# First gathered row tile of the expert phase split into three parts over three PSUM banks, with its semaphores, and a reordering of Pool waits before the gathers

A Trainium2 kernel in raw Bass, reviewed for correctness before it was run.

## The reference

~~~python
import numpy as np
import jax
import jax.numpy as jnp
def _softmax(x, axis=-1):
    return jax.nn.softmax(x, axis=axis)
def _gelu(x):
    return jax.nn.gelu(x, approximate=True)
def _silu(x):
    return jax.nn.silu(x)
def _sigmoid(x):
    return jax.nn.sigmoid(x)
def _layernorm(x, axis=-1, eps=1e-05):
    m = jnp.mean(x, axis=axis, keepdims=True)
    v = jnp.var(x, axis=axis, keepdims=True)
    return (x - m) / jnp.sqrt(v + eps)
def _scatter_add(tgt, idx, src, axis=0):
    return tgt.at[idx].add(src)
def _segment_sum(src, seg, n):
    return jax.ops.segment_sum(src, seg, n)
kernel_name = 'mk_prb_d1_jaxref_r8_7a434a'
def setup_inputs(seed: int=0):
    np.random.seed(seed)
    _w = jnp.asarray
    def _L0_attn_setup():
        import jax, jax.numpy as jnp
        import numpy as np
        B, N, D = (8, 128, 512)
        H = 8
        HEAD_DIM = D // H
        E = HEAD_DIM // H
        key = jax.random.key(seed)
        ks = jax.random.split(key, 7)
        s = 0.02
        return {'x': jax.random.normal(ks[0], (B, N, D), dtype=jnp.float32), 'Wqk_w': jax.random.normal(ks[1], (2 * HEAD_DIM, D), dtype=jnp.float32) * s, 'Wqk_b': jnp.zeros((2 * HEAD_DIM,), dtype=jnp.float32), 'Wv_w': jax.random.normal(ks[2], (HEAD_DIM, D), dtype=jnp.float32) * s, 'Wv_b': jnp.zeros((HEAD_DIM,), dtype=jnp.float32), 'Wo_w': jax.random.normal(ks[3], (D, HEAD_DIM), dtype=jnp.float32) * s, 'Wo_b': jnp.zeros((D,), dtype=jnp.float32)}
    _L0_attn_in = _L0_attn_setup()
    def _L0_ffn_setup():
        import jax, jax.numpy as jnp
        import numpy as np
        TOP_K = 2
        key = jax.random.key(seed)
        k0, k1, k2 = jax.random.split(key, 3)
        B, S, D, H, E = (4, 256, 512, 512, 8)
        sc = 1.0 / np.sqrt(D).astype(np.float32)
        x = jax.random.normal(k0, (B, S, D), dtype=jnp.float32)
        W_gate = jax.random.normal(k1, (D, E), dtype=jnp.float32) * sc
        b_gate = jnp.zeros((E,), dtype=jnp.float32)
        W_e = jax.random.normal(k2, (E, D, H), dtype=jnp.float32) * sc
        b_e = jnp.zeros((E, H), dtype=jnp.float32)
        return {'x': x, 'W_gate': W_gate, 'b_gate': b_gate, 'W_e': W_e, 'b_e': b_e}
    _L0_ffn_in = _L0_ffn_setup()
    _d = {'L0_attn_x': _L0_attn_in['x'], 'L0_attn_Wqk_w': _L0_attn_in['Wqk_w'], 'L0_attn_Wqk_b': _L0_attn_in['Wqk_b'], 'L0_attn_Wv_w': _L0_attn_in['Wv_w'], 'L0_attn_Wv_b': _L0_attn_in['Wv_b'], 'L0_attn_Wo_w': _L0_attn_in['Wo_w'], 'L0_attn_Wo_b': _L0_attn_in['Wo_b'], 'L0_ffn_W_gate': _L0_ffn_in['W_gate'], 'L0_ffn_b_gate': _L0_ffn_in['b_gate'], 'L0_ffn_W_e': _L0_ffn_in['W_e'], 'L0_ffn_b_e': _L0_ffn_in['b_e']}
    _x0 = _d['L0_attn_x']
    _d['L0_attn_x'] = jax.random.normal(jax.random.fold_in(jax.random.key(seed), 1), (4, 512, 512), dtype=_x0.dtype)
    del _x0
    return _d
def reference(L0_attn_x, L0_attn_Wqk_w, L0_attn_Wqk_b, L0_attn_Wv_w, L0_attn_Wv_b, L0_attn_Wo_w, L0_attn_Wo_b, L0_ffn_W_gate, L0_ffn_b_gate, L0_ffn_W_e, L0_ffn_b_e):
    def _L0_attn_ref(x, Wqk_w, Wqk_b, Wv_w, Wv_b, Wo_w, Wo_b):
        import jax, jax.numpy as jnp
        import numpy as np
        B, N, D = (8, 128, 512)
        H = 8
        HEAD_DIM = D // H
        E = HEAD_DIM // H
        b, n, _ = x.shape
        qk = (x @ Wqk_w.T + Wqk_b).reshape(b, n, H, E, 2)
        q = jnp.transpose(qk[..., 0], (0, 2, 1, 3))
        k = jnp.transpose(qk[..., 1], (0, 2, 1, 3))
        v = (x @ Wv_w.T + Wv_b).reshape(b, n, H, E)
        v = jnp.transpose(v, (0, 2, 1, 3))
        scores = jnp.einsum('bhqd,bhkd->bhqk', q, k)
        attn = jax.nn.softmax(scores, axis=-1) / jnp.asarray(HEAD_DIM ** 0.5, x.dtype)
        out = jnp.einsum('bhsl,bhlv->bhsv', attn, v)
        out = jnp.transpose(out, (0, 2, 1, 3)).reshape(b, n, H * E)
        return out @ Wo_w.T + Wo_b
    def _L0_ffn_ref(x, W_gate, b_gate, W_e, b_e):
        import jax, jax.numpy as jnp
        import numpy as np
        TOP_K = 2
        logits = x @ W_gate + b_gate
        _, top_idx = jax.lax.top_k(logits, TOP_K)
        y_all = jax.nn.relu(jnp.einsum('bsd,edh->bseh', x, W_e) + b_e)
        y = jnp.take_along_axis(y_all, top_idx[..., None], axis=2)
        return y.mean(axis=2)
    x = L0_attn_x
    xn = _layernorm(x, axis=-1)
    x = x + _L0_attn_ref(xn, L0_attn_Wqk_w, L0_attn_Wqk_b, L0_attn_Wv_w, L0_attn_Wv_b, L0_attn_Wo_w, L0_attn_Wo_b) + _L0_ffn_ref(xn, L0_ffn_W_gate, L0_ffn_b_gate, L0_ffn_W_e, L0_ffn_b_e)
    return x
_drawn_inputs = setup_inputs
def setup_inputs(seed=0):
    import zlib
    import numpy as np
    out = dict(_drawn_inputs(seed))
    spreads = {'L0_attn_Wqk_b': (0.0, 0.8),
     'L0_attn_Wv_b': (0.0, 0.8),
     'L0_attn_Wo_b': (0.0, 0.1),
     'L0_ffn_b_gate': (0.0, 0.1),
     'L0_ffn_b_e': (0.0, 0.1)}
    factors = {'L0_attn_Wqk_w': 8.0, 'L0_attn_Wv_w': 8.0, 'L0_attn_Wo_w': 8.0}
    for name, (base, spread) in spreads.items():
        noise = np.random.default_rng([zlib.crc32(name.encode()), seed]).standard_normal(out[name].shape)
        drawn = base * np.exp(spread * noise) if base else spread * noise
        out[name] = jnp.asarray(drawn.astype(out[name].dtype))
    for name, factor in factors.items():
        out[name] = (out[name] * factor).astype(out[name].dtype)
    return out
~~~

## The kernel before

This version passed the check below.

Parts that the change does not touch are left out, as marked.

~~~python
from contextlib import ExitStack
import concourse.bass as bass
from concourse import mybir
F32 = mybir.dt.float32
F32R = mybir.dt.float32r
BF16 = mybir.dt.bfloat16
F16 = mybir.dt.float16
I32 = mybir.dt.int32
U32 = mybir.dt.uint32
ALU = mybir.AluOpType
ACT = mybir.ActivationFunctionType
AX = mybir.AxisListType
P = 128
B, N, D = 4, 512, 512
T = B * N
NT = T // P
KC = D // P
H, HE = 8, 8
HD = H * HE
G = 2
HG = H // G
NE, F = 8, 512
QT = N // P
NS = (2 * T + NE * (P - 1)) // P
NSE = NS + NS % 2
NF = 8
NC = 2 * NT
EPS = 1e-5
BY_128 = 1.5 * 2.0 ** 30
VC = HE + 1
V0 = 2 * HD
GC = V0 + H * VC
PW = GC + NE
RI = 6
RW = 5
RING = 3
GROUPS = ((0, 2), (2, 4), (4, 6), (6, 8), (8, 12), (12, 16))
RX = 14
XF = 12
LATE = 4
NW = 2 * LATE
SCALES_AT = {0: 4, 2: 5}
SPLIT_STEP = dict(zip((5, 7, 9, 11, 13, 15), range(NW - 2)))
W_STEP = {0: 0, 1: 1, 3: 2, 5: 3, 7: 4, 9: 5, 11: 6, 12: 7}
LATE_STEP = {13: (LATE,), 14: (LATE + 1,), 15: (LATE + 2, LATE + 3)}
TOPS_AT = {8: (0,), **{i: (2 * i - 17, 2 * i - 16) for i in range(9, NT)}}
AFTER = NE - 1
K_LAY, Q_LAY = (0, 1, 1, 1), (0, 2, 0, 2)
FREE_0, FREE_1 = NT, 2 * NT
SCORES_AT = 5, 21
FIRST_UNIT_AT = NS - 2
assert SCORES_AT[0] + H * QT // 2 <= SCORES_AT[1] and SCORES_AT[1] + H * QT // 2 <= FIRST_UNIT_AT
TURNED_AT = {(0, 1): ("max", 1, 1), (0, 5): ("k", 3, 0), (0, 7): ("q", 3, 0), (1, 0): ("max", 2, 0), (1, 1): ("k", 3, 1), (1, 4): ("q", 3, 1), (2, 1): ("max", 2, 1), (2, 7): ("max", 3, 0), (3, 3): ("max", 3, 1)}
OUT_AT = (("o", 1), ("turn", 3), ("out", 5), ("out", 5), ("out", 7), ("out", 7))
LAST_OUT_AT = (("o", 2), ("turn", 3), ("out", 4), ("out", 4), ("out", 6), ("out", 7))
TURNS_AT = {18: ("k", 1), 20: ("q", 1), 32: ("k", 2), 34: ("q", 2)}
SCORES_IN = (0, 0, 2, 2, 2, 2, 1, 2, 1, 2, 1, 0, 1, 1, 2, 1, 2, 0, 2, 0, 1, 2, 0, 2, 1, 1, 1, 1, 2, 0, 1, 1, 1, 2, 2, 0, 2, 1, 2, 2, 2, 1, 1, 1, 0, 2, 0, 2, 1, 2, 1, 2, 0, 0, 0, 0, 0, 0, 0, 0, 0, 0, 0, 0)
FREE_AT = {e: (2 * T + (e + 1) * (P - 1)) // P for e in (3, 4, 5)}
BY_ROWS = [(b, g) for b in range(B - 1) for g in range(G) if (b, g) != (2, 1)]
def attention_and_experts(nc, x, wqk, bqk, wv, bv, wo, bo, wg, bg, we, be, out):
    x_rows = x.rearrange("b n d -> (b n) d")
    out_rows = out.rearrange("b n d -> (b n) d")
    xn_dram = nc.dram_tensor("xn_rows", (T, D), F32).ap()
    y_dram = nc.dram_tensor("expert_rows", (NS * P, F), F32).ap()
    ctx = ExitStack()
    with ctx:
        def sb(name, shape, dt, where=ctx):
            return where.enter_context(nc.sbuf_tensor(name, shape, dt))
        def sem(name):
            return ctx.enter_context(nc.semaphore(name))
# ... lines 71 to 162 left out
        ps_l = ctx.enter_context(nc.psum_tensor("ps_l", [P, 4, 512], F32))
        ps_r = ctx.enter_context(nc.psum_tensor("ps_r", [P, RING, 512], F32))
        ps_o = ctx.enter_context(nc.psum_tensor("ps_o", [P, 512], F32))
# ... lines 166 to 194 left out
        w_in = [sem(f"w_in{s}") for s in range(RW)]
        late_in = [sem(f"late_in{s}") for s in range(NE - LATE)]
        w_hi_made = sem("w_hi_made")
        w_lo_made = sem("w_lo_made")
        bias_e_in = [sem(f"bias_e_in{k}") for k in range(2)]
        mask_ready = sem("mask_ready")
        ramp_ready = sem("ramp_ready")
        counted = sem("counted")
        experts_known = sem("experts_known")
        hot_ready = sem("hot_ready")
        pairs_ready = sem("pairs_ready")
        values_hot = sem("values_hot")
        tokens_found = sem("tokens_found")
        gather_ready = sem("gather_ready")
        rows_in = [sem(f"rows_in{s}") for s in range(RI)]
        rows_turned = sem("rows_turned")
        rows_hi = sem("rows_hi")
        rows_lo = sem("rows_lo")
        half_turned = sem("half_turned")
        half_hi = sem("half_hi")
        half_lo = sem("half_lo")
        y_made = sem("y_made")
        y_biased = sem("y_biased")
        y_done = sem("y_done")
        y_out = [sem(f"y_out{s}") for s in range(4)]
        k_laid = [sem(f"k_laid{b}") for b in range(B)]
        q_laid = [sem(f"q_laid{b}") for b in range(B)]
        misc_filled = sem("misc_filled")
        freed_by_act = sem("freed_by_act")
        freed_by_dve = sem("freed_by_dve")
        scores_ready = sem("scores_ready")
        max_laid = sem("max_laid")
        max_moved = sem("max_moved")
        logits_ready = sem("logits_ready")
        exp_done = sem("exp_done")
        pv_done = sem("pv_done")
        values_wide = sem("values_wide")
        o_kept = sem("o_kept")
        o_laid = sem("o_laid")
# ... lines 234 to 254 left out
        def tile_jobs(n):
# ... lines 256 to 258 left out
            return {14: [("max", 0, 0)], 22: [("max", 0, 1)], 30: [("max", 1, 0)],
                    FIRST_UNIT_AT: [("first", 0, j) for j in range(HG)]}.get(n, [])
        def batch_scores(b, first, count):
            return [("score", b, HG * (a // (HG * QT)) + a % HG, a // HG % QT) for a in range(first, first + count)]
        def tile_scores(n):
# ... lines 264 to 285 left out
        TAIL = ("o", 0), ("o", 1), ("turn", 0), ("out", 0), ("turn", 1), ("out", 1), ("out", 2), ("out", 3), ("out", 4)
        LAST = 2 * HG * B - 1
# ... lines 288 to 300 left out
        KEPT = ("k", "q", "max", "turn", "first")
        score_no = {item: n for n, item in enumerate(item for item in ring if item[0] == "score")}
        misc_no = {item: n for n, item in enumerate(item for item in ring if item[0] != "score")}
        act_no = {item: n for n, item in enumerate(item for item in ring if item[0] in KEPT)}
        dve_no = {item: n for n, item in enumerate(item for item in ring if item[0] not in KEPT)}
        group_scores = {(b, g): [item for item in ring if item[0] == "score" and item[1] == b and item[2] // HG == g] for b in range(B) for g in range(G)}
        def ring_bank(item):
            return ps_r[:, in_bank[item], :] if in_bank[item] < RING else ps_o[:]
        def wait_kept(eng, item):
            if item[0] in KEPT:
                eng.wait_ge(freed_by_act, act_no[item] + 1)
            else:
                eng.wait_ge(freed_by_dve, dve_no[item] + 1)
        def wait_bank(eng, item):
            for other in user_before[item]:
                wait_kept(eng, other)
        def wait_moved(eng, b, g):
            eng.wait_ge(max_moved, 16 * 2 * QT * (G * b + g + 1))
        def wait_filled(eng, job):
            eng.wait_ge(misc_filled, misc_no[job] + 1)
        def wait_tail(eng, kind, part):
            eng.wait_ge(misc_filled, len(misc_no) + TAIL.index((kind, part)) + 1)
        first_half_2 = ps_r[:, in_bank[ring[0]], 0:D // 2]
        def logit_pair(half):
            return (ps_t, ps_y)[half]
        def last_sums(part):
            return (ps_o[:], ps_r[:, RING - 1, :])[part]
        def tail_bank(i):
            return (ps_l[:, 2, :], ps_r[:, 2, :], ps_o[:], ps_l[:, 3, :], ps_r[:, 0, :])[i]
        def v_columns(ap):
            return ap[:, :, V0:GC].rearrange("p c (h e) -> p c h e", e=VC)
        ramp_ps, lower_ps = ps_t[:, 0, 0:NSE], ps_t[:, 0, NE * NE:2 * NE * NE].rearrange("p (e f) -> p e f", e=NE)
        pairs_ps, tokens_ps = ps_t[:, 0, P:2 * P], ps_t[:, 0, 3 * P + 2 * NC:3 * P + 3 * NC]
        ramp_pairs = pairs_ps.bitcast(F16).rearrange("p (c k) -> p c k", k=2)
        token_pairs = tokens_ps[:, 0:NC // 2].bitcast(F16).rearrange("p (j k) -> p j k", k=2)
        place = ps_t[:, 0, 2 * P:2 * P + NT * NE].rearrange("p (i e) -> p i e", e=NE)
        slot_f = ps_t[:, 0, 3 * P:3 * P + NC].rearrange("p (r i) -> p r i", r=2)
        assert NSE <= NE * NE and 2 * NE * NE <= P and NT * NE <= P and T <= 2 ** 11 and (NT - 2) % 2 == 0
        slot_t = ps_t[:, 0, 3 * P + NC:3 * P + 2 * NC].rearrange("p (r i) -> p r i", r=2)
        wp_ps = ps_r[:, 0:2, :].rearrange("p a (c n) -> p (a c) n", c=2)[:, :, 0:3 * HD]
        def x_buf(i):
            at = i % RX
# ... lines 343 to 358 left out
        def norm_group(i):
            return [first <= i < end for first, end in GROUPS].index(True)
        def lay_out(eng, step, steps, b, which):
            s, first, hi_at, lo_at, laid = ((0, 0.0, (2, 10), 18, q_laid[b]) if which == "q" else
                                            (1, 1.0, (2, 18), 10, k_laid[b]))
            exact = proj[:, QT * b:QT * (b + 1), 0:2 * HD].rearrange("p i (h e s) -> p i h e s", e=HE, s=2)[:, :, :, :, s]
            heads = lay[(Q_LAY if which == "q" else K_LAY)[b]][:].rearrange("p i (h c) -> p i h c", c=32)
            for at in hi_at:
                eng.tensor_copy(heads[:, :, :, at:at + HE].bitcast(F32R), exact).then_inc(step, 1)
            eng.memset(heads[:, :, :, 0:2], first).then_inc(step, 1)
            steps[0] += 3
            eng.wait_ge(step, steps[0])
            eng.tensor_tensor(heads[:, :, :, lo_at:lo_at + HE], exact, heads[:, :, :, hi_at[0]:hi_at[0] + HE],
                              ALU.subtract).then_inc(laid, 1)
        block = ctx.enter_context(nc.Block())
        @block.sync
        def _(sp):
# ... lines 376 to 405 left out
            load_bias_e(0)
            sp.wait_ge(rows_turned, 2)
            load_bias_e(1)
            def move_max(b, g):
# ... lines 410 to 418 left out
            MOVES_AT = {15: (0, 0), 23: (0, 1), 31: (1, 0)}
            ACC_AT = {FREE_AT[3] - 1: range(0, 7), FREE_AT[4] - 1: range(7, 15), FREE_AT[5] - 1: range(15, NT)}
# ... lines 421 to 427 left out
            def store(i):
# ... lines 429 to 432 left out
                else:
                    for part in range(2):
                        sp.wait_ge(last_made, part + 1)
                        cs = query_halves[part]
                        sp.dma_start(out_rows[i * P:(i + 1) * P, cs], res[:, i % 4, cs]).then_inc(res_out[i % 4], 16)
                    return
                sp.dma_start(out_rows[i * P:(i + 1) * P, :], res[:, i % 4, :]).then_inc(res_out[i % 4], 16)
# ... lines 440 to 446 left out
        def _(pool):
            steps = [0]
            def link(ins):
                steps[0] += 1
                ins.then_inc(pool_step, 1)
                pool.wait_ge(pool_step, steps[0])
            link(pool.memset(ident[:], 0.0))
            pool.affine_select(out=ident[:], in_=ident[:], compare_op=ALU.not_equal, fill=1.0, base=0,
# ... lines 455 to 470 left out
            def pool_scales(g):
# ... lines 472 to 480 left out
                pool.tensor_tensor(small[:, 6, ts], mean, s, ALU.mult).then_inc(norm_ready, 1)
                pool.tensor_scalar(small[:, 5, ts], s, -1.0, None, ALU.mult).then_inc(norm_ready, 1)
            def low_half(c):
                e, half = divmod(c, 2)
# ... lines 485 to 487 left out
                pool.tensor_tensor(w_split[:, e, 1, cs, :], w_split[:, e, 1, cs, :].bitcast(F32), w_split[:, e, 0, cs, :].bitcast(F32),
                                   ALU.subtract).then_inc(w_lo_made, 1)
            for w in (wp_hi, wp_lo):
                pool.memset(v_columns(w[:])[:, :, :, HE].bitcast(F32), 0.0).then_inc(sums_ready, 1)
# ... lines 492 to 496 left out
            pool_scales(2)
            pool_scales(3)
            pool.wait_ge(wo_in, 16)
            pool.tensor_copy(weight_buf(2).rearrange("p (c r k) -> p c r k", c=KC, r=2),
                             weight_buf(3)[:, 0:KC * HD].rearrange("p (c k) -> p c k", c=KC).unsqueeze(2).to_broadcast([P, KC, 2, HD])).then_inc(wo_doubled, 1)
            pool.wait_ge(consts_ready, 6)
            pool.tensor_copy(ramp_2[:], ramp[:].unsqueeze(2).to_broadcast([P, P, 2])).then_inc(pairs_ready, 1)
            pool.tensor_copy(token_2[:], token_i[:]).then_inc(pairs_ready, 1)
            for c in range(NW - 1):
                if c in SCALES_AT:
                    pool_scales(SCALES_AT[c])
                low_half(c)
            pool.wait_ge(projected, NT)
            pool.wait_ge(proj_kept, NT)
            pool.wait_ge(ramp_ready, 4)
            link(pool.memset(lay_0[:], 0.0))
            lay_out(pool, pool_step, steps, 0, "k")
            low_half(NW - 1)
            wait_filled(pool, ("k", 0, 1))
            lay_out(pool, pool_step, steps, 0, "q")
            for s in range(4):
                pool.wait_ge(xn_out[s], 16 * NT // 4)
            pool.wait_ge(xn_made, NT)
            pool.wait_ge(gather_ready, 1)
            def gather(n):
                if n >= RI:
                    pool.wait_ge(rows_turned, n - RI + 1)
                pool.indirect_dma_start(row_in[:, n % RI, :], None, xn_dram,
                                        bass.IndirectOffsetOnAxis(ap=gather_i[:, n:n + 1], axis=0)).then_inc(rows_in[n % RI], 16)
            for n in range(RI):
                if n == 3:
                    pool.wait_ge(experts_known, 1)
                    pool.wait_ge(gather_ready, 2)
                gather(n)
            pool.wait_ge(half_bias, 1)
            def widen(b):
                tiles = slice(QT * b, QT * (b + 1))
                heads = proj[:, tiles, V0:GC].rearrange("p i (g j e) -> p i g j e", g=G, e=VC)
                pool.tensor_copy(first_values(b)[:, :, 0:VC], heads[:, 0, 0]).then_inc(values_wide, 1)
                pool.tensor_copy(second_values(b)[:, :, :, VC:2 * VC], heads[:, :, 1]).then_inc(values_wide, 1)
            for n in range(NS):
                if n == 10:
# ... lines 539 to 585 left out
        def _(act):
# ... lines 587 to 597 left out
            act.dma_start(bias_row[:, GC:PW], one(bg)).then_inc(biases_in, 16)
            act.dma_start(weight_buf(3)[:, 0:KC * HD], wo.rearrange("(p c) k -> p (c k)", c=KC)).then_inc(wo_in, 16)
            def split_w(c):
                e, half = divmod(c, 2)
# ... lines 602 to 605 left out
                act.activation(w_split[:, e, 0, 2 * half:2 * half + 2, :], w_split[:, e, 1, 2 * half:2 * half + 2, :].bitcast(F32),
                               ACT.Copy).then_inc(w_hi_made, 1)
            def hi(i):
                act.wait_ge(turned, i + 1)
                if i >= 2:
                    act.wait_ge(projected, i - 1)
                act.activation(t_hi[:, i % 2, :], ps_t[:, i % 2, :], ACT.Copy).then_inc(hi_made, 1)
            def projection_halves():
                act.wait_ge(weights_turned, 1)
                act.activation(wp_hi[:, :, 0:V0], wp_ps[:, :, 0:V0], ACT.Copy).then_inc(weights_split, 1)
                act.activation(v_columns(wp_hi[:])[:, :, :, 0:HE], wp_ps[:, :, V0:3 * HD].rearrange("p c (h e) -> p c h e", e=HE),
                               ACT.Copy).then_inc(weights_split, 1)
            for i in range(NT):
                act.wait_ge(norm_ready, 2 * (norm_group(i) + 1))
# ... lines 620 to 627 left out
                if i == 1:
                    act.wait_ge(gate_turned, 1)
                    act.activation(wp_hi[:, :, GC:PW], gate_t, ACT.Copy).then_inc(weights_split, 1)
                if i >= 1:
                    hi(i - 1)
                if i == 1:
                    act.wait_ge(bias_spread, 1)
                    act.activation(bias_p[:], bias_ps, ACT.Copy).then_inc(bias_kept, 1)
                if i == 2:
                    act.dma_start(bias_o[:], row(bo)).then_inc(bias_o_in, 16)
                if i in SPLIT_STEP:
                    split_w(SPLIT_STEP[i])
            hi(NT - 1)
            act.wait_ge(consts_ready, 6)
            act.wait_ge(lo_made, NT - 1)
            act.wait_ge(pairs_ready, 2)
            act.activation(ramp_ps, ramp[:, 0:NSE], ACT.Copy).then_inc(ramp_ready, 1)
            act.activation(pairs_ps, ramp_2[:].rearrange("p c k -> p (c k)").bitcast(F32), ACT.Copy).then_inc(ramp_ready, 1)
            act.activation(tokens_ps[:, 0:NC // 2], token_2[:].rearrange("p r i -> p (r i)").bitcast(F32), ACT.Copy).then_inc(ramp_ready, 1)
            act.activation(lower_ps, lower[:], ACT.Copy).then_inc(ramp_ready, 1)
            for c in range(NW - 2, NW):
                split_w(c)
            act.wait_ge(bias_o_in, 16)
            act.activation(bias_o[:], bias_o[:], ACT.Copy, scale=0.5).then_inc(half_bias, 1)
            act.wait_ge(wo_turned, 1)
            act.activation(by_columns(wo_hi), wo_ps, ACT.Copy).then_inc(wo_split, 1)
            for c in range(NW, NW + 4):
                split_w(c)
            def rows_high(n):
                if n == 0:
                    act.wait_ge(half_turned, 1)
                    act.activation(t_hi[:, 0, 0:D // 2], ps_t[:, 0, 0:D // 2], ACT.Copy).then_inc(half_hi, 1)
                    act.wait_ge(rows_turned, 1)
                    act.activation(t_hi[:, 0, D // 2:D], first_half_2, ACT.Copy).then_inc(rows_hi, 1)
                    return
                act.wait_ge(rows_turned, n + 1)
                if n >= 2:
                    act.wait_ge(y_made, n - 1)
                act.activation(t_hi[:, n % 2, :], ps_t[:, n % 2, :], ACT.Copy).then_inc(rows_hi, 1)
            def relu(n):
                act.wait_ge(y_biased, n + 1)
                act.activation(row_mid[:, n % 4, :], row_mid[:, n % 4, :], ACT.Relu, scale=0.5).then_inc(y_relu, 1)
            def keep(kind, b, g):
                job = (kind, b, g)
                wait_filled(act, job)
                if kind == "first":
                    act.wait_ge(y_made, FREE_1)
                    act.activation(probs[:, 0, g, :], ring_bank(job), ACT.Exp).then_inc(freed_by_act, 1)
                    return
                if kind == "k":
                    if b == 2:
                        act.wait_ge(y_made, FREE_1)
# ... lines 680 to 682 left out
                elif kind == "max":
                    if b >= 1:
                        wait_moved(act, b - 1, g)
                    act.activation(max_rows[:, g, :], ring_bank(job)[0:2 * QT * HG, 0:P], ACT.Copy).then_inc(freed_by_act, 1)
                    return
                else:
                    if b >= 1:
                        wait_filled(act, ("out", b - 1, QT - 1))
                    dst = o_t[:]
                act.activation(dst, ring_bank(job), ACT.Copy).then_inc(freed_by_act, 1)
            def exponentials(n, half):
                act.wait_ge(logits_ready, 2 * n + half - 1)
# ... lines 695 to 698 left out
                for cs in query_halves if (n, half) == (LAST, 1) else [slice(0, N)]:
                    act.activation(probs[:, n % 2, 2 * half:2 * half + 2, cs], logit_pair(half)[:, :, cs], ACT.Exp).then_inc(exp_done, 1)
            for job in ring[0:4]:
                keep(*job)
# ... lines 703 to 717 left out
            def keep_o(units):
                act.wait_ge(pv_done, units)
                b = (units - 1) // (2 * HG)
                if b >= 1:
                    wait_filled(act, ("o", b - 1, 0))
                act.activation(o_sum[:, 0, :], ps_o[:], ACT.Copy).then_inc(o_kept, 1)
            for b in range(B):
                for u in range(2 * HG):
# ... lines 726 to 735 left out
            for part in range(2):
                act.wait_ge(pv_done, LAST + 1 + part)
                act.activation(o_sum[:, 1, query_halves[part]], last_sums(part)[:, query_halves[part]], ACT.Copy).then_inc(o_kept, 1)
            wait_filled(act, ("out", B - 2, QT - 1))
            for part in range(2):
                wait_tail(act, "turn", part)
                act.activation(o_t[:, query_halves[part]], ps_y[:, part, query_halves[part]], ACT.Copy).then_inc(o_kept, 1)
            act.wait_ge(res_out[(NT - 1) % 4], 16 * ((NT - 1) // 4))
            for part in range(2):
                cs = query_halves[part]
                wait_tail(act, "out", QT - 1 + part)
                act.activation(res[:, (NT - 1) % 4, cs], tail_bank(QT - 1 + part)[:, cs], ACT.Copy).then_inc(last_made, 1)
        @block.vector
        def _(dve):
            steps = [0]
            def link(ins):
                steps[0] += 1
                ins.then_inc(dve_step, 1)
                dve.wait_ge(dve_step, steps[0])
            def moments(i):
                x_landed(dve, i)
# ... lines 757 to 759 left out
            def variance(g):
                ts = slice(*GROUPS[g])
                dve.wait_ge(dve_step, steps[0])
                dve.tensor_scalar(ps_o[:, ts], mv[:, ts, 1], EPS, None, ALU.add).then_inc(var_ready, 1)
            ENDS = {end - 1 for first, end in GROUPS[2:]}
            def later_moments(i):
# ... lines 766 to 781 left out
            def low(i):
# ... lines 783 to 785 left out
                dve.tensor_tensor(t_lo[:, i % 2, :], ps_t[:, i % 2, :], t_hi[:, i % 2, :].bitcast(F32),
                                  ALU.subtract).then_inc(lo_made, 1)
            def keep_proj(i):
                dve.wait_ge(projected, i + 1)
# ... lines 790 to 807 left out
            dve.wait_ge(weights_split, 2)
            dve.tensor_tensor(wp_lo[:, :, 0:V0], wp_ps[:, :, 0:V0], wp_hi[:, :, 0:V0].bitcast(F32), ALU.subtract).then_inc(weights_split, 1)
            dve.tensor_tensor(v_columns(wp_lo[:])[:, :, :, 0:HE], wp_ps[:, :, V0:3 * HD].rearrange("p c (h e) -> p c h e", e=HE),
                              v_columns(wp_hi[:])[:, :, :, 0:HE].bitcast(F32), ALU.subtract).then_inc(weights_split, 1)
            dve.wait_ge(weights_split, 5)
            dve.tensor_tensor(wp_lo[:, :, GC:PW], gate_t, wp_hi[:, :, GC:PW].bitcast(F32),
                              ALU.subtract).then_inc(weights_split, 1)
            scales(1)
            ahead = {0: (5, 6), 1: (7, 8)}
# ... lines 817 to 825 left out
            top_f = ps_o[:, 0:2 * NT].rearrange("p (r i) -> p r i", r=2)
            def choose(first, end, chosen):
                ts = slice(first, end)
                dve.wait_ge(dve_step, steps[0])
                link(dve.tensor_copy(top_f[:, :, ts], top_i[:, ts, 0:2].rearrange("p i r -> p r i")))
                link(dve.tensor_tensor(pick[:, :, ts], ramp[:, 0:NE].unsqueeze(1).unsqueeze(1).to_broadcast([P, 2, end - first, NE]),
# ... lines 832 to 852 left out
            rows = slot_q[:, 0, :].rearrange("p (r g k) -> p r g k", r=2, k=2)
            def tiles_hot(hot, first, end):
                return dve.tensor_tensor(hot[:], ramp_pairs[:, first:end, :].unsqueeze(1).to_broadcast([P, NC // 2, end - first, 2]),
                                         tiles.unsqueeze(2).to_broadcast([P, NC // 2, end - first, 2]), ALU.is_equal)
# ... lines 857 to 873 left out
            dve.tensor_copy(slots_i[:], slot_f).then_inc(dve_step, 1)
            steps[0] += 1
            link(dve.tensor_tensor(te_cmp[:], ecol[:, 3:4, :].to_broadcast([P, NS, NE]),
                                   ramp_ps[:, 0:NS].unsqueeze(2).to_broadcast([P, NS, NE]), ALU.is_le))
            link(dve.tensor_reduce(te_f[:], te_cmp[:], AX.X, ALU.add))
            dve.tensor_scalar(expert_i[:], te_f[:], float(NE - 1), None, ALU.min).then_inc(experts_known, 1)
            def late_low(c):
                e, half = divmod(c, 2)
                dve.wait_ge(late_in[e - LATE], 16)
                dve.wait_ge(w_hi_made, c + 1)
                cs = slice(2 * half, 2 * half + 2)
                dve.tensor_tensor(w_split[:, e, 1, cs, :], w_split[:, e, 1, cs, :].bitcast(F32), w_split[:, e, 0, cs, :].bitcast(F32),
                                  ALU.subtract).then_inc(w_lo_made, 1)
            dve.wait_ge(wo_split, 1)
            dve.tensor_tensor(by_columns(wo_lo), wo_ps, by_columns(wo_hi).bitcast(F32), ALU.subtract).then_inc(wo_split, 1)
            dve.wait_ge(tokens_found, 2)
            dve.tensor_copy(gather_i[:, NF:NS], ps_y[:, 1, NF:NS]).then_inc(gather_ready, 1)
            def rows_low(n):
                if n == 0:
                    dve.wait_ge(half_hi, 1)
                    dve.tensor_tensor(t_lo[:, 0, 0:D // 2], ps_t[:, 0, 0:D // 2], t_hi[:, 0, 0:D // 2].bitcast(F32),
                                      ALU.subtract).then_inc(half_lo, 1)
                    dve.wait_ge(rows_hi, 1)
                    dve.tensor_tensor(t_lo[:, 0, D // 2:D], first_half_2, t_hi[:, 0, D // 2:D].bitcast(F32),
                                      ALU.subtract).then_inc(rows_lo, 1)
                    return
                dve.wait_ge(rows_hi, n + 1)
                dve.tensor_tensor(t_lo[:, n % 2, :], ps_t[:, n % 2, :], t_hi[:, n % 2, :].bitcast(F32),
                                  ALU.subtract).then_inc(rows_lo, 1)
            late_low(NW)
            dve.wait_ge(experts_known, 1)
            def maximum(item):
                kind, b, h, i = item
                dve.wait_ge(scores_ready, score_no[item] + 1)
                if b >= 2 and item == group_scores[b, 0][0]:
                    dve.wait_ge(max_laid, 2 * (b - 1))
                dve.tensor_reduce(row_max[:, b % 2, h, i:i + 1], ring_bank(item), AX.X, ALU.max).then_inc(freed_by_dve, 1)
            def lay_max(b, g):
                wait_kept(dve, group_scores[b, g][-1])
                mx = row_max[:, b % 2, HG * g:HG * (g + 1), :].rearrange("p h i -> p i h")
                if (b, g) in BY_ROWS:
                    if b >= 1:
                        wait_filled(dve, ("max", b - 1, g))
# ... lines 917 to 921 left out
                link(dve.tensor_scalar(high.bitcast(F32R), mx, -1.0, None, ALU.mult))
                dve.scalar_tensor_tensor(out=rest, in0=mx, scalar=-1.0, in1=high, op0=ALU.mult, op1=ALU.subtract).then_inc(max_laid, 1)
            for n in range(NS + 1):
                if n < NS:
# ... lines 926 to 954 left out
            def lay_both(b):
                job = ("o", b, 0)
                wait_filled(dve, job)
                if b >= 1:
                    wait_filled(dve, ("turn", b - 1, 0))
                lay_sums(ring_bank(job), slice(0, QT)).then_inc(freed_by_dve, 1)
                wait_kept(dve, job)
                link(dve.tensor_copy(o_tok[:, :, 0:HD].bitcast(F32R), o_exact[:]))
                dve.tensor_tensor(o_tok[:, :, HD:2 * HD], o_exact[:], o_tok[:, :, 0:HD], ALU.subtract).then_inc(o_laid, 1)
            def lay_o(b, g):
                job = ("o", b, g)
# ... lines 966 to 975 left out
                dve.tensor_tensor(o_tok[:, :, HD + g * HG * HE:HD + (g + 1) * HG * HE], o_exact[:, :, cs],
                                  o_tok[:, :, cs], ALU.subtract).then_inc(o_laid, 1)
            def result(b, i):
                n = QT * b + i
# ... lines 980 to 1003 left out
            def lay_half(piece):
# ... lines 1005 to 1013 left out
                dve.tensor_tensor(o_tok[:, ts, HD + HG * HE:HD + 2 * HG * HE], o_exact[:, ts, cs], o_tok[:, ts, cs],
                                  ALU.subtract).then_inc(o_laid, 1)
            for piece in range(2):
                lay_half(piece)
# ... lines 1018 to 1024 left out
        def _(pe):
# ... lines 1026 to 1116 left out
            def logits(b, u, half):
# ... lines 1118 to 1123 left out
                else:
                    pe.wait_ge(rows_lo, NS)
                if kt == 0 and half == 0:
                    if (b, g) in BY_ROWS:
# ... lines 1128 to 1135 left out
            def values(b, u):
                g, kt = divmod(u, QT)
                n = 2 * HG * b + u
                if n == 0:
                    wait_kept(pe, ("first", 0, HG - 1))
                else:
                    pe.wait_ge(exp_done, 2 * n)
                if n == 0:
                    wait_kept(pe, [item for item in ring if in_bank[item] == RING][-1])
                elif u == 0 or (b, u) == (B - 1, HG):
                    pe.wait_ge(o_kept, b + u // HG)
# ... lines 1147 to 1150 left out
                if by_halves and kt == 0:
                    wait_kept(pe, [item for item in ring if in_bank[item] == RING - 1][-1])
                for part, cs in enumerate(query_halves if by_halves else [slice(0, N)]):
                    if n == LAST and part == 1:
# ... lines 1155 to 1166 left out
            def last_rows(part):
# ... lines 1168 to 1170 left out
                pe.matmul(tail_bank(QT - 1 + part)[:, cs], ident[:], acc[:, NT - 1, cs], start=True, stop=False)
            def unread(count, columns=D, bank=ps_r[:, 2, :]):
                for _ in range(count):
                    pe.matmul(bank[:, 0:columns], ones[:], ones[:].unsqueeze(1).to_broadcast([P, columns // P, P]), start=True, stop=True)
# ... lines 1175 to 1194 left out
            unread(1)
            def list_tokens(hot, first, end):
                for c in range(NC):
                    g, r, k = c // 4, c // 2 % 2, c % 2
                    if first == 0 and c % 4 == 0:
                        pe.wait_ge(hot_ready, g + 1)
                    j = r * NT // 2 + g
                    mm = pe.matmul(ps_y[:, 1, first:end], hot_row[:, j, :, k], hot[:, j, :, k], start=(c == 0), stop=(c == NC - 1))
                mm.then_inc(tokens_found, 1)
            pe.wait_ge(values_hot, 1)
            list_tokens(hot_val, 0, NF)
            for job in ring[2:4]:
                fill(*job)
            pe.wait_ge(values_hot, 2)
            list_tokens(hot_val_2, NF, NSE)
            unread(6, D, ps_y[:, 0, :])
            def turn_rows(n):
                pe.wait_ge(rows_in[n % RI], 16 * (n // RI + 1))
                if n >= 2:
                    pe.wait_ge(rows_lo, n - 1)
                elif n == 1:
                    pe.wait_ge(wo_split, 2)
                if n == 0:
                    wait_kept(pe, ring[0])
                for c in range(KC):
                    at = ps_t[:, n % 2, c * P:(c + 1) * P]
                    if n == 0 and c >= KC // 2:
                        at = first_half_2[:, (c - KC // 2) * P:(c - KC // 2 + 1) * P]
                    mm = pe.transpose(at, row_in[:, n % RI, c * P:(c + 1) * P], ident[:])
                    if n == 0 and c == KC // 2 - 1:
                        mm.then_inc(half_turned, 1)
                mm.then_inc(rows_turned, 1)
            pe.wait_ge(experts_known, 1)
            turn_rows(0)
            for n in range(NS):
                last = max(1, min(n, NE - 1))
                e = pe.value_load(expert_i[0:1, n:n + 1], min_val=0, max_val=last)
                if 0 < n < NS - 1:
                    turn_rows(n + 1)
                if n == 0:
                    pe.wait_ge(half_hi, 1)
                    pe.wait_ge(half_lo, 1)
                else:
                    pe.wait_ge(rows_hi, n + 1)
                    pe.wait_ge(rows_lo, n + 1)
                if n >= 2:
                    pe.wait_ge(y_biased, n - 1)
                if n < NE:
                    pe.wait_ge(w_hi_made, 2 * (n + 1))
                    pe.wait_ge(w_lo_made, 2 * (n + 1))
                k = 0
                for c in range(KC):
                    ks = slice(c * P, (c + 1) * P)
                    if n == 0 and c == KC // 2:
                        turn_rows(1)
                        pe.wait_ge(rows_hi, 1)
                        pe.wait_ge(rows_lo, 1)
                    for a, w in ((t_hi, 0), (t_hi, 1), (t_lo, 0)):
                        rhs = w_split[:, 0:last + 1, w, c, :][:, bass.ds(e, 1), :].rearrange("p a h -> p (a h)")
                        mm = pe.matmul(ps_y[:, n % 2, :], a[:, n % 2, ks], rhs, start=(k == 0), stop=(k == 3 * KC - 1))
                        k += 1
                mm.then_inc(y_made, 1)
                for item in tile_scores(n):
                    scores(item)
                for job in tile_jobs(n):
                    if job[0] == "first":
                        first_logits(job)
                    else:
                        fill(*job)
            for b in range(B):
                for u in range(2 * HG):
                    n = 2 * HG * b + u
                    if n == 0:
                        continue
                    logits(b, u, 0)
                    for item in half_scores[2 * n]:
# ... lines 1271 to 1314 left out
_INS = ['L0_attn_x', 'L0_attn_Wqk_w', 'L0_attn_Wqk_b', 'L0_attn_Wv_w', 'L0_attn_Wv_b', 'L0_attn_Wo_w', 'L0_attn_Wo_b',
        'L0_ffn_W_gate', 'L0_ffn_b_gate', 'L0_ffn_W_e', 'L0_ffn_b_e']
_OUTS = [((B, N, D), 'float32')]
def kernel(**inputs):
# ... lines 1319 to 1324 left out
    for name in _INS:
        a = _np.ascontiguousarray(inputs[name])
        arrays[f"in_{name}_dram"] = a
        args.append(nc.dram_tensor(f"in_{name}_dram", a.shape, _mybir.dt.from_np(a.dtype), kind="ExternalInput").ap())
    for i, (shape, dtype) in enumerate(_OUTS):
        dt = _mybir.dt.from_np(_np.dtype(dtype))
        args.append(nc.dram_tensor(f"out_{i}_dram", shape, dt, kind="ExternalOutput").ap())
# ... lines 1332 to 1335 left out
~~~

## The change

The first expert tile has nothing to hide its latency behind, so its four transposes are cut into parts of one, one and two column chunks. Each part has its own PSUM bank: `ps_t` bank 0 and the banks of `ring[0]` and `ring[1]`. ScalarE can then round one part and VectorE take its remainder while TensorE turns the next, and the first expert matmuls start after one chunk instead of two. Pool also takes its waits for the normalised rows in DRAM before it lays out q for batch 0.

~~~diff
--- before.py
+++ after.py
@@ -209,11 +209,11 @@
         rows_in = [sem(f"rows_in{s}") for s in range(RI)]
         rows_turned = sem("rows_turned")
         rows_hi = sem("rows_hi")
         rows_lo = sem("rows_lo")
-        half_turned = sem("half_turned")
-        half_hi = sem("half_hi")
-        half_lo = sem("half_lo")
+        part_turned = sem("part_turned")
+        part_hi = sem("part_hi")
+        part_lo = sem("part_lo")
         y_made = sem("y_made")
         y_biased = sem("y_biased")
         y_done = sem("y_done")
         y_out = [sem(f"y_out{s}") for s in range(4)]
@@ -319,9 +319,13 @@
         def wait_filled(eng, job):
             eng.wait_ge(misc_filled, misc_no[job] + 1)
         def wait_tail(eng, kind, part):
             eng.wait_ge(misc_filled, len(misc_no) + TAIL.index((kind, part)) + 1)
-        first_half_2 = ps_r[:, in_bank[ring[0]], 0:D // 2]
+        FIRST_PARTS = (0, 1), (1, KC // 2), (KC // 2, KC)
+        def first_part(part, c):
+            where = (ps_t[:, 0, :], ps_r[:, in_bank[ring[0]], :], ps_r[:, in_bank[ring[1]], :])[part]
+            first, end = FIRST_PARTS[part]
+            return where[:, (c - first) * P:(c - first + 1) * P] if c is not None else where[:, 0:(end - first) * P]
         def logit_pair(half):
             return (ps_t, ps_y)[half]
         def last_sums(part):
             return (ps_o[:], ps_r[:, RING - 1, :])[part]
@@ -511,13 +515,13 @@
             pool.wait_ge(ramp_ready, 4)
             link(pool.memset(lay_0[:], 0.0))
             lay_out(pool, pool_step, steps, 0, "k")
             low_half(NW - 1)
-            wait_filled(pool, ("k", 0, 1))
-            lay_out(pool, pool_step, steps, 0, "q")
             for s in range(4):
                 pool.wait_ge(xn_out[s], 16 * NT // 4)
             pool.wait_ge(xn_made, NT)
+            wait_filled(pool, ("k", 0, 1))
+            lay_out(pool, pool_step, steps, 0, "q")
             pool.wait_ge(gather_ready, 1)
             def gather(n):
                 if n >= RI:
                     pool.wait_ge(rows_turned, n - RI + 1)
@@ -654,12 +658,14 @@
             for c in range(NW, NW + 4):
                 split_w(c)
             def rows_high(n):
                 if n == 0:
-                    act.wait_ge(half_turned, 1)
-                    act.activation(t_hi[:, 0, 0:D // 2], ps_t[:, 0, 0:D // 2], ACT.Copy).then_inc(half_hi, 1)
-                    act.wait_ge(rows_turned, 1)
-                    act.activation(t_hi[:, 0, D // 2:D], first_half_2, ACT.Copy).then_inc(rows_hi, 1)
+                    for part, (first, end) in enumerate(FIRST_PARTS):
+                        if end == KC:
+                            act.wait_ge(rows_turned, 1)
+                        else:
+                            act.wait_ge(part_turned, part + 1)
+                        act.activation(t_hi[:, 0, first * P:end * P], first_part(part, None), ACT.Copy).then_inc(rows_hi if end == KC else part_hi, 1)
                     return
                 act.wait_ge(rows_turned, n + 1)
                 if n >= 2:
                     act.wait_ge(y_made, n - 1)
@@ -889,14 +895,16 @@
             dve.wait_ge(tokens_found, 2)
             dve.tensor_copy(gather_i[:, NF:NS], ps_y[:, 1, NF:NS]).then_inc(gather_ready, 1)
             def rows_low(n):
                 if n == 0:
-                    dve.wait_ge(half_hi, 1)
-                    dve.tensor_tensor(t_lo[:, 0, 0:D // 2], ps_t[:, 0, 0:D // 2], t_hi[:, 0, 0:D // 2].bitcast(F32),
-                                      ALU.subtract).then_inc(half_lo, 1)
-                    dve.wait_ge(rows_hi, 1)
-                    dve.tensor_tensor(t_lo[:, 0, D // 2:D], first_half_2, t_hi[:, 0, D // 2:D].bitcast(F32),
-                                      ALU.subtract).then_inc(rows_lo, 1)
+                    for part, (first, end) in enumerate(FIRST_PARTS):
+                        if end == KC:
+                            dve.wait_ge(rows_hi, 1)
+                        else:
+                            dve.wait_ge(part_hi, part + 1)
+                        cs = slice(first * P, end * P)
+                        dve.tensor_tensor(t_lo[:, 0, cs], first_part(part, None), t_hi[:, 0, cs].bitcast(F32),
+                                          ALU.subtract).then_inc(rows_lo if end == KC else part_lo, 1)
                     return
                 dve.wait_ge(rows_hi, n + 1)
                 dve.tensor_tensor(t_lo[:, n % 2, :], ps_t[:, n % 2, :], t_hi[:, n % 2, :].bitcast(F32),
                                   ALU.subtract).then_inc(rows_lo, 1)
@@ -1215,27 +1223,25 @@
                 elif n == 1:
                     pe.wait_ge(wo_split, 2)
                 if n == 0:
                     wait_kept(pe, ring[0])
+                    wait_kept(pe, ring[1])
+                    for part, (first, end) in enumerate(FIRST_PARTS):
+                        for c in range(first, end):
+                            mm = pe.transpose(first_part(part, c), row_in[:, 0, c * P:(c + 1) * P], ident[:])
+                        mm.then_inc(rows_turned if end == KC else part_turned, 1)
+                    return
                 for c in range(KC):
-                    at = ps_t[:, n % 2, c * P:(c + 1) * P]
-                    if n == 0 and c >= KC // 2:
-                        at = first_half_2[:, (c - KC // 2) * P:(c - KC // 2 + 1) * P]
-                    mm = pe.transpose(at, row_in[:, n % RI, c * P:(c + 1) * P], ident[:])
-                    if n == 0 and c == KC // 2 - 1:
-                        mm.then_inc(half_turned, 1)
+                    mm = pe.transpose(ps_t[:, n % 2, c * P:(c + 1) * P], row_in[:, n % RI, c * P:(c + 1) * P], ident[:])
                 mm.then_inc(rows_turned, 1)
             pe.wait_ge(experts_known, 1)
             turn_rows(0)
             for n in range(NS):
                 last = max(1, min(n, NE - 1))
                 e = pe.value_load(expert_i[0:1, n:n + 1], min_val=0, max_val=last)
                 if 0 < n < NS - 1:
                     turn_rows(n + 1)
-                if n == 0:
-                    pe.wait_ge(half_hi, 1)
-                    pe.wait_ge(half_lo, 1)
-                else:
+                if n > 0:
                     pe.wait_ge(rows_hi, n + 1)
                     pe.wait_ge(rows_lo, n + 1)
                 if n >= 2:
                     pe.wait_ge(y_biased, n - 1)
@@ -1248,8 +1254,11 @@
                     if n == 0 and c == KC // 2:
                         turn_rows(1)
                         pe.wait_ge(rows_hi, 1)
                         pe.wait_ge(rows_lo, 1)
+                    elif n == 0:
+                        pe.wait_ge(part_hi, c + 1)
+                        pe.wait_ge(part_lo, c + 1)
                     for a, w in ((t_hi, 0), (t_hi, 1), (t_lo, 0)):
                         rhs = w_split[:, 0:last + 1, w, c, :][:, bass.ds(e, 1), :].rearrange("p a h -> p (a h)")
                         mm = pe.matmul(ps_y[:, n % 2, :], a[:, n % 2, ks], rhs, start=(k == 0), stop=(k == 3 * KC - 1))
                         k += 1
~~~

## The check

The check is the build for the chip, then a run in the instruction-level simulator with its race detector on. The run must end, and the outputs must be finite and agree with the reference within bounds. The ways it can end:

A. it passes
B. a data race: two accesses to the same memory (SBUF, PSUM or DRAM) that nothing orders, a PSUM bank conflict among them
C. a semaphore race: a wait that different increments can meet, or an increment or clear that is not ordered with a wait and can change what the wait sees
D. deadlock or hang: instructions wait on each other for ever, whether the build finds the cycle, the simulator stops, or the run times out
E. NaN or inf turns up in an output or on the way
F. wrong values: finite, but they differ from the reference by more than the check allows
G. a read of memory that was never written or still holds another tile's data, or an access out of bounds
H. the build refuses the kernel: no space, an operand or instruction that the hardware rules do not allow, or a check of the builder such as low-precision accumulation
I. the chip stops the program with an error

## The review, before the run

**Sizes.** `KC = D // P` = 4, so `FIRST_PARTS` is (0,1), (1,2), (2,4). The slices in `first_part` are 128, 128 and 256 columns wide. They match `t_hi[:, 0, first * P:end * P]` and the `t_lo` slice, and the offsets `(c - first) * P` are right.

**PSUM banks.**
- Each part has its own bank, so TensorE writes one while ScalarE and VectorE read others. The PSUM page of the Trainium skill makes same-bank access by two engines an error, and the split respects that.
- `wait_kept(pe, ring[0])` and the new `wait_kept(pe, ring[1])` cover the earlier users of the two ring banks. ScalarE runs `keep` for `ring[0:4]` before the row tiles, so those waits are met.
- `ring[2]` and `ring[3]` are filled before `turn_rows(0)`, so neither may share the bank of `ring[1]`. Nor may `in_bank[ring[1]]` equal `RING`. The assignment is not shown, which leaves a small doubt.
- The next ring items come from `tile_scores` at n = 5. TensorE must have waited for `rows_lo` by then.
- `turn_rows(2)` rewrites `ps_t` bank 0 only after `rows_lo` reaches 1, which VectorE raises after all three parts.

**Producer chain.** TensorE raises `part_turned` twice and then `rows_turned`. ScalarE waits for 1, 2 and `rows_turned` 1, and raises `part_hi` twice and then `rows_hi`. VectorE follows with `part_lo` twice and then `rows_lo`. Each semaphore has one incrementing engine, so no wait is ambiguous.

**Pool order.** The `xn_out` and `xn_made` waits now precede `lay_out(..., "q")`. They depend on the normalised tiles and their stores, which should not need q. The guard `wait_filled(pool, ("k", 0, 1))` still stands before `lay_0` is overwritten. All waits still precede the gathers. No cycle is visible here.

**Consumer waits on TensorE, the least trusted place.** In the n = 0 trip of the expert loop the code is `if n == 0 and c == KC // 2:` … `elif n == 0:` with `pe.wait_ge(part_hi, c + 1)` and `pe.wait_ge(part_lo, c + 1)`. Going through `for c in range(KC)`:
- c = 0 waits for `part_hi` and `part_lo` ≥ 1. Part 0 supplies it.
- c = 1 waits for ≥ 2. Part 1 supplies it.
- c = 2 takes the first branch: `turn_rows(1)`, then `rows_hi` and `rows_lo` ≥ 1. Part 2 supplies it.
- c = 3 is not `KC // 2`, so it falls into the `elif` and waits for `part_hi` ≥ 4.

The increment is `.then_inc(rows_hi if end == KC else part_hi, 1)`. Only the parts ending at 1 and 2 raise `part_hi`, so its final value is 2. `part_lo` also ends at 2. `rows_high(0)` and `rows_low(0)` each run once, and no later tile touches these semaphores. The wait for 4 can never be met.

TensorE therefore stops before the three matmuls of c = 3 in the first tile, and `y_made` never reaches 1. `turn_rows(1)` has already been issued, so ScalarE and VectorE may finish tile 1's halves. Tile 2 is turned only in trip n = 1, so the other engines then starve. Everything behind `y_made` and later values of `rows_turned` stays blocked. No output row can be completed.

The branch needed a bound such as `c < KC // 2`. The old code waited only before the loop and at c = 2, so c = 3 passed freely.

**Numerics and uninitialised reads.** The data and the split arithmetic are unchanged. Every part is written before it is read.

Chances: A 2%, B 2%, C 1%, D 92%, E 0%, F 1%, G 1%, H 1%, I 0%.

Forecast: D.

## The result

The version deadlocked.

~~~text
DeadlockException: Deadlock detected!
simulate(): machine quiescent with 7 timeline(s) still parked — deadlock:
  core 0 I-1053: parked on SemWait { wait: SyncWait { sync_type: semaphore, id: 179, ant_name: Some("y_biased"), wait_mode: sem_ge_imm, wait_value: Some(1), wait_reg: None }, receive_overhead_ns: 8 }
  core 0 I-1055: parked on DeviceAcquire { device: Engine { engine: Activation, component: WAIT_STAGE }, role: OTHER, parts: DeviceParts { mask: 65535, mode: 0 } }
  core 0 I-124: parked on SemWait { wait: SyncWait { sync_type: semaphore, id: 180, ant_name: Some("y_done"), wait_mode: sem_ge_imm, wait_value: Some(1), wait_reg: None }, receive_overhead_ns: 0 }
  core 0 I-1819: parked on SemWait { wait: SyncWait { sync_type: semaphore, id: 178, ant_name: Some("y_made"), wait_mode: sem_ge_imm, wait_value: Some(1), wait_reg: None }, receive_overhead_ns: 11 }
  core 0 I-3601: parked on SemWait { wait: SyncWait { sync_type: semaphore, id: 176, ant_name: Some("part_hi"), wait_mode: sem_ge_imm, wait_value: Some(4), wait_reg: None }, receive_overhead_ns: 12 }
  core 0 I-469: parked on SemWait { wait: SyncWait { sync_type: semaphore, id: 237, ant_name: Some("y_relu"), wait_mode: sem_ge_imm, wait_value: Some(1), wait_reg: None }, receive_overhead_ns: 35 }
  core 0 I-472: parked on DeviceAcquire { device: Engine { engine: Pool, component: WAIT_STAGE }, role: OTHER, parts: DeviceParts { mask: 65535, mode: 0 } }
  Core 0: PE is stuck at I-3601 (EventSemaphore, just before kernel.py:1263): part_hi (Sem176) is 2 and must be >= 4. Everything found on this core that adds to it has run; ACT I-1043 (Activation, kernel.py:667) is the last in program order.
  Core 0: ACT is stuck at I-1053 (Activation, kernel.py:675): y_biased (Sem179) is 0 and must be >= 1. DVE I-1820 (TensorTensor, kernel.py:944) would add 1, but comes 2 instructions after I-1819, where DVE is stuck; 38 more instructions would add to it.
  Core 0: SP is stuck at I-124 (DMACopy, kernel.py:427): y_done (Sem180) is 0 and must be >= 1. PL I-469 (TensorTensor, kernel.py:547) would add 1, but PL is stuck at it; 38 more instructions would add to it.
  Core 0: PL is stuck at I-469 (TensorTensor, kernel.py:547): y_relu (Sem237) is 0 and must be >= 1. ACT I-1053 (Activation, kernel.py:675) would add 1, but ACT is stuck at it; 38 more instructions would add to it.
  Core 0: DVE is stuck at I-1819 (EventSemaphore, just before kernel.py:944): y_made (Sem178) is 0 and must be >= 1. PE I-3616 (Matmult, kernel.py:1263) would add 1, but comes 5 instructions after I-3601, where PE is stuck; 38 more instructions would add to it.
~~~

## The repair

A later version passed the same check. Against the failing version:

~~~diff
--- before.py
+++ after.py
@@ -1249,19 +1249,19 @@
                     pe.wait_ge(w_hi_made, 2 * (n + 1))
                     pe.wait_ge(w_lo_made, 2 * (n + 1))
                 k = 0
                 for c in range(KC):
                     ks = slice(c * P, (c + 1) * P)
                     if n == 0 and c == KC // 2:
                         turn_rows(1)
                         pe.wait_ge(rows_hi, 1)
                         pe.wait_ge(rows_lo, 1)
-                    elif n == 0:
+                    elif n == 0 and c < KC // 2:
                         pe.wait_ge(part_hi, c + 1)
                         pe.wait_ge(part_lo, c + 1)
                     for a, w in ((t_hi, 0), (t_hi, 1), (t_lo, 0)):
                         rhs = w_split[:, 0:last + 1, w, c, :][:, bass.ds(e, 1), :].rearrange("p a h -> p (a h)")
                         mm = pe.matmul(ps_y[:, n % 2, :], a[:, n % 2, ks], rhs, start=(k == 0), stop=(k == 3 * KC - 1))
                         k += 1
                 mm.then_inc(y_made, 1)
                 for item in tile_scores(n):
                     scores(item)
~~~

## Why

In the first expert tile, TensorE waits for a semaphore value that the kernel never produces. These lines inside `for c in range(KC)` cause it:

`if n == 0 and c == KC // 2:` … `elif n == 0:` `pe.wait_ge(part_hi, c + 1)` `pe.wait_ge(part_lo, c + 1)`

`KC = D // P` is 4, so at n = 0 the chunk loop runs c = 0, 1, 2, 3. The `if` takes c = 2 only. The `elif` therefore takes 0, 1 and 3, and asks `part_hi` for 1, 2 and 4.

The supply is smaller. `FIRST_PARTS` is (0, 1), (1, 2), (2, 4). ScalarE raises `rows_hi if end == KC else part_hi`, so only the first two parts add to `part_hi`. The third part raises `rows_hi`. `rows_high` takes this branch only for n = 0, so `part_hi` ends at 2. `part_lo` is raised by the same pattern on VectorE and also ends at 2.

In code order on TensorE:
- `turn_rows(0)` issues all three parts.
- c = 0 and c = 1 pass their waits.
- c = 2 calls `turn_rows(1)` and passes on `rows_hi` and `rows_lo` at 1.
- c = 3 then asks `part_hi` for 4.

The report names this wait: PE is stuck at I-3601, "part_hi (Sem176) is 2 and must be >= 4". It also says "Everything found on this core that adds to it has run". So this is not a cycle. No instruction holds the missing increments, because none exists.

The other stops lie downstream. `mm.then_inc(y_made, 1)` follows the chunk loop, so `y_made` stays 0 and DVE parks on it. The DVE instruction that would raise `y_biased` comes after that stop, so ACT parks on `y_biased`. PL waits for `y_relu`, which ACT would raise, and SP waits for `y_done`, which PL would raise. The report gives one next incrementer and "38 more" in each case. That makes 39 in all, which is NS = 5112 // 128, so none of the row tiles has completed `y_made`.

The repair is the single line `elif n == 0 and c < KC // 2:`. Now c = 3 takes neither branch and waits for nothing new. That is a cure, not a silencing. Part 2 covers chunks 2 and 3 together, and its `rows_hi` and `rows_lo` were already awaited at c = 2, earlier on the same engine. The data for c = 3 is therefore already ordered before its matmuls.

The repair leaves the rest of the change in place: `first_part` and its three banks, the extra `wait_kept(pe, ring[1])`, and the reordered Pool waits. The repaired version passes with all of them, so none of them caused the failure. The report stops at `part_hi` and does not show the `part_lo` wait for 4. By the same count that wait would also never be met (a version with only the `part_hi` wait fixed: not run).

## On a chip

The code asks a semaphore for 4 when only 2 increments exist, so TensorE should stop on a chip as well and the execute should time out (not run on a chip). This rests on the count in the code. The page "Debugging Trainium Hangs" in the Trainium skill also lists unsatisfiable semaphore waits among the usual causes of a kernel-level hang.

## The review in hindsight

The review was right in both cause and letter. The deciding step was to walk the chunk loop through all four values instead of stopping at the three parts: "c = 3 is not `KC // 2`, so it falls into the `elif` and waits for `part_hi` ≥ 4." It then counted the increments and found 2. The tool gave the same two numbers.

One remark on the aftermath was loose. The review explained the starvation of the other engines by tile 2 not being turned until trip n = 1. The report shows them parked on the first tile's own chain of `y_made`, `y_biased`, `y_relu` and `y_done`. The review also named `y_made`, so the verdict is not affected.

Its doubt about the bank of `ring[1]` was fair to leave open, because the assignment is left out. The repaired version keeps that bank and passes.

## What to carry to other kernels

When a stage is cut into unequal parts but its consumer still loops over the original chunks, tabulate every loop value against the value it waits for, and compare the largest with the total number of increments. An `else`, or an `elif` that does not bound the index, after a test for one index catches the indices above it as well as those below. When the last part signals on a different semaphore from the others, check that no later iteration returns to the first one. A report that says everything found that adds to a semaphore has run points to missing increments or a wait value set too high, rather than to a cycle on that core.
